# Transformer block stack: fp8-style grouped attention, alibi attention and routed feed-forward layers

A Trainium2 kernel in raw Bass, and a series of changes to it. Each change is traced through the code, then its result is given.

In `attention0`, 16 batches of 8 head groups run as a software pipeline: `pipeline` calls `step(b, g, live, more)` on the tensor, vector, gpsimd and scalar engines, and each call works on groups zero to six lags behind g. The tensor engine projects, transposes, scores and weighs into eight PSUM tensors; the scalar engine copies results out and takes exponentials; the vector engine takes statistics, normalises, finds row maxima and rounds to an fp8 grid; gpsimd computes the scales. Buffers have one, two or eight slots, and counting semaphores order every producer and consumer: a wait for n + 1 means group n is ready, and `reach` guards the reuse of a slot. `bY` holds the output accumulation of a batch in its first half and the transposed input of the next batch in its second half. Routed feed-forward layers and a second attention follow.

## The inputs

The reference program's inputs, by name, type and shape:

~~~text
x: float32 [16, 128, 256]
ctx_2048: float32 [16, 128, 256]
mask_BxS2_bf1: bool [16, 128]
g_xattn: float32 [2]
g_ffn: float32 [2]
L0_xattn_ln_w: float32 [256]
L0_xattn_ln_b: float32 [256]
L0_xattn_wq: float32 [2048, 256]
L0_xattn_wq_scale: float32 []
L0_xattn_q_in_scale: float32 [256]
L0_xattn_wqx: float32 [2048, 256]
L0_xattn_wqx_scale: float32 []
L0_xattn_qx_in_scale: float32 [256]
L0_xattn_wk: float32 [1024, 256]
L0_xattn_wk_scale: float32 []
L0_xattn_k_in_scale: float32 [256]
L0_xattn_wv: float32 [1024, 256]
L0_xattn_wv_scale: float32 []
L0_xattn_v_in_scale: float32 [256]
L0_xattn_w_kv_x: float32 [2048, 256]
L0_xattn_qln_w: float32 [128]
L0_xattn_qln_b: float32 [128]
L0_xattn_kln_w: float32 [128]
L0_xattn_kln_b: float32 [128]
L0_xattn_qxln_w: float32 [128]
L0_xattn_qxln_b: float32 [128]
L0_xattn_kxln_w: float32 [128]
L0_xattn_kxln_b: float32 [128]
L0_xattn_wproj: float32 [256, 4096]
L0_xattn_proj_w_scale: float32 []
L0_xattn_proj_in_scale: float32 []
L0_xattn_proj_smooth: float32 [4096]
L0_ffn_gate_w: float32 [16, 256]
L0_ffn_expert_gate_up: float32 [16, 352, 256]
L0_ffn_expert_down: float32 [16, 256, 176]
L0_ffn_shared_gate_up: float32 [1408, 256]
L0_ffn_shared_down: float32 [256, 704]
L0_ffn_shared_gate_vec: float32 [1, 256]
L1_xattn_Wq: float32 [256, 256]
L1_xattn_Wk: float32 [256, 64]
L1_xattn_Wv: float32 [256, 64]
L1_xattn_Wo: float32 [256, 256]
L1_ffn_gate_w: float32 [8, 256]
L1_ffn_w1: float32 [8, 256, 176]
L1_ffn_w2: float32 [8, 176, 256]
L1_ffn_w3: float32 [8, 256, 176]
L1_ffn_sw1: float32 [256, 176]
L1_ffn_sw2: float32 [176, 256]
L1_ffn_sw3: float32 [256, 176]
~~~

## The kernel

This version passes the check below. Parts that the changes do not touch are left out, as marked.

~~~python
from contextlib import ExitStack
import concourse.bass as bass
from concourse import mybir
F32, BF16, F16 = mybir.dt.float32, mybir.dt.bfloat16, mybir.dt.float16
U16, U8 = mybir.dt.uint16, mybir.dt.uint8
ALU = mybir.AluOpType
ACT = mybir.ActivationFunctionType
AX = mybir.AxisListType.X
P = 128
B, S, D = 16, 128, 256
KT = D // P
G, HPG, DH = 8, 2, 128
NT0, NT1 = 28, 13
E0, K0, E1, K1 = 16, 4, 8, 2
ROUTED_SCALE = 2.5
H1, G1, DH1 = 16, 4, 16
CH = 4
NC = B // CH
EPS = 1e-5
FP8_MAX = 448.0
QS = 2.0 ** -8
WS = 2.0 ** 6
ROUND = 1.5 * 2.0 ** 30
VEC = {}
# ... lines 25 to 27 left out
NVEC = sum(n for _, n in VEC.values())
def reach(eng, sem, value):
    if not isinstance(value, int) or value > 0:
        eng.wait_ge(sem, value)
# ... lines 32 to 35 left out
class Memory:
    def __init__(self, nc, ctx):
        self.nc, self.ctx, self.sems = nc, ctx, []
    def sb(self, name, shape, dt):
        return self.ctx.enter_context(self.nc.sbuf_tensor(name, shape, dt))
    def ps(self, name, shape, dt):
        return self.ctx.enter_context(self.nc.psum_tensor(name, shape, dt))
    def sem(self, name):
        self.sems.append(self.ctx.enter_context(self.nc.semaphore(name)))
        return self.sems[-1]
# ... lines 46 to 48 left out
            def _(pool):
                for sem in self.sems + list(others):
                    pool.sem_clear(sem)
def split_weights(nc, mem, tag, chunks, extra_sync=None, extra_vector=None, extra_pool=None):
    RING = 4
# ... lines 54 to 91 left out
        def _(pool):
            if extra_pool:
                extra_pool(pool)
# ... lines 95 to 118 left out
def attention0(nc, mem, r):
    SCALE = float(DH) ** -0.5
    w4, wkv, wproj, ctxp, x, ident, vec = r["w4"], r["wkvx"], r["wproj"], r["ctx"], r["x"], r["ident"], r["vecs"]
    with ExitStack() as ctx:
        m = Memory(nc, ctx)
# ... lines 124 to 127 left out
        xh = m.sb("xh", [P, D], F32)
        xh2 = m.sb("xh2", [P, D], F32)
        xl = m.sb("xl", [P, KT, S], F32)
        xscaled = m.sb("xscaled", [P, 4, KT, S], BF16)
        xclip = m.sb("xclip", [P, 4, KT, S], F16)
        xq = m.sb("xq", [P, 4, KT, S], F16)
        st = m.sb("st", [P, 6, 6], F32)
        mv = m.sb("mv", [P, 2, 6, 2], F32)
        ve = m.sb("ve", [P, 6], F32)
        negmean = m.sb("negmean", [P, 2], F32)
        rs = m.sb("rs", [P, 2, 6], F32)
        nb = m.sb("nb", [P, 2, 2], F32)
        qn = m.sb("qn", [P, 2, 4, DH], F32)
        kv = m.sb("kv", [P, 8, 4, DH], F32)
        qT = m.sb("qT", [P, 2, 4, S], F32)
        kT = m.sb("kT", [P, 2, 2, S], F32)
        top = m.sb("top", [P, 4], F32)
        ntop = m.sb("ntop", [P, 2, 4], F32)
        prob = m.sb("prob", [P, 2, 4, S], F32)
        total = m.sb("total", [P, 2, 4], F32)
        rtotal = m.sb("rtotal", [P, 4], F32)
        pT = m.sb("pT", [P, 2, 4, S], F32)
        oscaled = m.sb("oscaled", [P, 4, S], BF16)
        oclip = m.sb("oclip", [P, 4, S], F16)
        catq = m.sb("catq", [P, 2, 4, S], F16)
        bq = m.ps("bq", [P, 4, DH], F32)
        bk = m.ps("bk", [P, 4, DH], F32)
        bqT = m.ps("bqT", [P, 4, S], F32)
        bkT = m.ps("bkT", [P, 4, S], F32)
        bS = m.ps("bS", [P, 4, S], F32)
        bP = m.ps("bP", [P, 4, S], F32)
        bO = m.ps("bO", [P, 4, S], F32)
        bY = m.ps("bY", [P, 2, D], F32)
        q_projected, k_projected = m.sem("q_projected"), m.sem("k_projected")
        stats_taken, moments_ready, scales_ready = m.sem("stats_taken"), m.sem("moments_ready"), m.sem("scales_ready")
        ve_ready, rs_ready, negmean_ready = m.sem("ve_ready"), m.sem("rs_ready"), m.sem("negmean_ready")
        q_taken, k_taken = m.sem("q_taken"), m.sem("k_taken")
        q_normed, k_normed = m.sem("q_normed"), m.sem("k_normed")
        q_turned, k_turned = m.sem("q_turned"), m.sem("k_turned")
        qT_ready, kT_ready = m.sem("qT_ready"), m.sem("kT_ready")
        scored, top_found, ntop_ready = m.sem("scored"), m.sem("top_found"), m.sem("ntop_ready")
# ... lines 169 to 175 left out
        waited, pool_waited = m.sem("waited"), m.sem("pool_waited")
        x_scaled, x_clipped, xq_ready = m.sem("x_scaled"), m.sem("x_clipped"), m.sem("xq_ready")
        def n_of(b, off):
            return b * G + off
        def pipeline(eng, step):
            for g in range(G):
                step(0, g, lambda lag, g=g: g >= lag, True)
            with eng.Fori(1, B - 1) as b:
                for g in range(G):
                    step(b, g, lambda lag: True, True)
            for g in range(G):
                step(B - 1, g, lambda lag: True, False)
            for g in range(6):
                step(B, g, lambda lag, g=g: g < lag, False)
        ctx_block = ExitStack()
        block = ctx_block.enter_context(nc.Block())
        @block.tensor
        def _(pe):
            def turn_x(b):
                reach(pe, xl_ready, b)
                pe.wait_ge(xh2_ready, b + 1)
                for k in range(KT):
                    done = nc.tensor.transpose(bY[:, 1, k * P:(k + 1) * P], xh2[:, k * P:(k + 1) * P], ident)
                done.then_inc(x_turned, 1)
            def turn_qk(b, off):
                n, t = n_of(b, off), off % 2
                reach(pe, qT_ready, n)
                pe.wait_ge(q_normed, n + 1)
                for h in range(4):
                    done = nc.tensor.transpose(bqT[:, h, :], qn[:, t, h, :], ident)
                done.then_inc(q_turned, 1)
                reach(pe, kT_ready, n)
                pe.wait_ge(k_normed, n + 1)
                for j in range(2):
                    done = nc.tensor.transpose(bkT[:, j, :], kv[:, off % 8, 2 * j, :], ident)
                done.then_inc(k_turned, 1)
            def project(b, g):
                n = n_of(b, g)
                if g == 0:
                    pe.wait_ge(xq_ready, b + 1)
                reach(pe, q_taken, n)
                for j in range(2):
                    for a in range(KT * 2):
                        k, part = a // 2, a % 2
                        done = nc.tensor.matmul(bq[:, 2 * j:2 * j + 2, :].rearrange("p a b -> p (a b)"),
                                                xq[:, j, k, :], w4[j][part][:, k, g * 256:(g + 1) * 256],
                                                start=(a == 0), stop=(a == 3))
                done.then_inc(q_projected, 1)
                reach(pe, k_taken, n)
                for j in range(2, 4):
                    for a in range(KT * 2):
                        k, part = a // 2, a % 2
                        nc.tensor.matmul(bk[:, j - 2, :], xq[:, j, k, :],
                                         w4[j][part][:, k, g * 128:(g + 1) * 128],
                                         start=(a == 0), stop=(a == 3))
                pairs = [(k, cp, wp) for k in range(KT) for cp, wp in ((0, 0), (0, 1), (1, 0))]
                for a, (k, cp, wp) in enumerate(pairs):
                    done = nc.tensor.matmul(bk[:, 2:4, :].rearrange("p a b -> p (a b)"), ctxp[cp][:, k, b, :],
                                            wkv[wp][:, k, g * 256:(g + 1) * 256],
                                            start=(a == 0), stop=(a == len(pairs) - 1))
                done.then_inc(k_projected, 1)
            def score(b, off):
                n, t = n_of(b, off), off % 2
                reach(pe, exp_done, n)
                pe.wait_ge(qT_ready, n + 1)
                pe.wait_ge(kT_ready, n + 1)
                for h in range(4):
                    done = nc.tensor.matmul(bS[:, h, :], qT[:, t, h, :], kT[:, t, h // HPG, :], start=True, stop=True)
                done.then_inc(scored, 1)
            def turn_p(b, off):
                n, t = n_of(b, off), off % 2
                reach(pe, pT_ready, n)
                pe.wait_ge(p_normed, n + 1)
                pe.wait_ge(p_last_normed, n + 1)
                for h in range(4):
                    done = nc.tensor.transpose(bP[:, h, :], prob[:, t, h, :], ident)
                done.then_inc(p_turned, 1)
            def weigh_v(b, off):
                n, t = n_of(b, off), off % 2
                reach(pe, o_taken, n)
                pe.wait_ge(pT_ready, n + 1)
                for h in range(4):
                    done = nc.tensor.matmul(bO[:, h, :], kv[:, off % 8, 2 * (h // HPG) + 1, :], pT[:, t, h, :],
                                            start=True, stop=True)
                done.then_inc(o_ready, 1)
            def project_out(b, off, more):
                n, t, g = n_of(b, off), off % 2, off % G
                pe.wait_ge(cat_ready, n + 1)
                if g == 0:
                    reach(pe, y_added, b)
                    if more:
                        pe.wait_ge(xl_ready, b + 2)
                for h in range(4):
                    for part in range(2):
                        done = nc.tensor.matmul(bY[:, 0, :], catq[:, t, h, :], wproj[part][:, g, h, :],
                                                start=(g == 0 and h == 0 and part == 0),
                                                stop=(g == G - 1 and h == 3 and part == 1))
                done.then_inc(projected, 1)
            def step(b, g, live, more):
                if live(3):
                    score(b, g - 3)
                if live(4):
                    turn_p(b, g - 4)
                if live(2):
                    turn_qk(b, g - 2)
                if live(6):
                    project_out(b, g - 6, more)
                if more and g == 5:
                    turn_x(b + 1)
                if live(0):
                    project(b, g)
                if live(5):
                    weigh_v(b, g - 5)
            turn_x(0)
            pipeline(pe, step)
        @block.vector
        def _(dve):
            def v(name, i):
                return vec[:, VEC[name][0] + i:VEC[name][0] + i + 1]
            def x_first_stats(b):
                nc.vector.bn_stats(xst[:, 0, :], x[:, b, :]).then_inc(x_stats, 1)
                dve.wait_ge(x_stats, b * 2 + 1)
                dve.sem_inc(waited, 1)
                nc.vector.bn_aggr(xmv[:, 0, :], xst[:, 0, :]).then_inc(x_moments, 1)
            def x_first_norm(b):
                dve.wait_ge(x_rs, b * 2 + 1)
                nc.vector.tensor_scalar(xh[:], x[:, b, :], xmv[:, 0, 0:1], xrs[:, 0, :],
                                        ALU.subtract, ALU.mult).then_inc(xh_ready, 1)
                dve.wait_ge(xh_ready, b + 1)
                nc.vector.bn_stats(xst[:, 1, :], xh[:]).then_inc(x_stats, 1)
                dve.wait_ge(x_stats, b * 2 + 2)
                dve.sem_inc(waited, 1)
                nc.vector.bn_aggr(xmv[:, 1, :], xst[:, 1, :]).then_inc(x_moments, 1)
            def x_second_norm(b):
                dve.wait_ge(x_rs, b * 2 + 2)
                nc.vector.tensor_scalar(xh2[:], xh[:], xmv[:, 1, 0:1], xrs[:, 1, :],
                                        ALU.subtract, ALU.mult).then_inc(xh2_ready, 1)
            def take_x(b):
                reach(dve, x_scaled, b)
                dve.wait_ge(x_turned, b + 1)
                for k in range(KT):
                    done = nc.vector.tensor_scalar(xl[:, k, :], bY[:, 1, k * P:(k + 1) * P], v("ln_w", k), v("ln_b", k),
                                                   ALU.mult, ALU.add)
                done.then_inc(xl_ready, 1)
            def x_clip(b):
                reach(dve, xq_ready, b)
                dve.wait_ge(x_scaled, b + 1)
                nc.vector.tensor_scalar(xclip[:], xscaled[:], FP8_MAX * QS, -FP8_MAX * QS,
                                        ALU.min, ALU.max).then_inc(x_clipped, 1)
            def x_round(b):
                reach(dve, k_projected, n_of(b, 0))
                dve.wait_ge(x_clipped, b + 1)
                nc.vector.tensor_scalar(xq[:].bitcast(U16), xclip[:].bitcast(U16), ROUND, -ROUND,
                                        ALU.add, ALU.add).then_inc(xq_ready, 1)
            def q_stats(b, off):
                n, t = n_of(b, off), off % 2
                reach(dve, moments_ready, n)
                dve.wait_ge(q_taken, n + 1)
                for h in range(4):
                    nc.vector.bn_stats(st[:, h, :], qn[:, t, h, :])
            def k_stats(b, off):
                n = n_of(b, off)
                dve.wait_ge(k_taken, n + 1)
                nc.vector.bn_stats(st[:, 4, :], kv[:, off % 8, 0, :])
                nc.vector.bn_stats(st[:, 5, :], kv[:, off % 8, 2, :]).then_inc(stats_taken, 1)
            def moments(b, off):
                n, t = n_of(b, off), off % 2
                dve.wait_ge(stats_taken, n + 1)
                dve.sem_inc(waited, 1)
                for h in range(6):
                    done = nc.vector.bn_aggr(mv[:, t, h, :], st[:, h, :])
                done.then_inc(moments_ready, 1)
            def norm_q(b, off):
                n, t = n_of(b, off), off % 2
                dve.wait_ge(rs_ready, n + 1)
                for h in range(4):
                    done = nc.vector.tensor_scalar(qn[:, t, h, :], qn[:, t, h, :], mv[:, t, h, 0:1],
                                                   rs[:, t, h:h + 1], ALU.subtract, ALU.mult)
                done.then_inc(q_normed, 1)
            def invert_total(b, off):
                n, t = n_of(b, off), off % 2
                reach(dve, p_normed, n)
                reach(dve, p_last_normed, n)
                dve.wait_ge(exp_done, n + 1)
                nc.vector.reciprocal(rtotal[:], total[:, t, :]).then_inc(rtotal_ready, 1)
            def norm_p(b, off):
                n, t = n_of(b, off), off % 2
                dve.wait_ge(rtotal_ready, n + 1)
                for h in range(3):
                    done = nc.vector.tensor_scalar(prob[:, t, h, :], prob[:, t, h, :], rtotal[:, h:h + 1], None, ALU.mult)
                done.then_inc(p_normed, 1)
            def find_top(b, off):
                n, t = n_of(b, off), off % 2
                reach(dve, ntop_ready, n)
                dve.wait_ge(scored, n + 1)
                nc.vector.tensor_reduce(top[:], bS[:], AX, ALU.max).then_inc(top_found, 1)
            def negate_top(b, off):
                n, t = n_of(b, off), off % 2
                dve.wait_ge(top_found, n + 1)
                nc.vector.tensor_scalar(ntop[:, t, :], top[:], -SCALE, None, ALU.mult).then_inc(ntop_ready, 1)
            def smooth_out(b, off):
                n, g = n_of(b, off), off % G
                reach(dve, o_clipped, n)
                dve.wait_ge(o_ready, n + 1)
                smooth = r["rsmooth"][:, 4 * g:4 * g + 4].unsqueeze(2).broadcast_to([P, 4, S])
                nc.vector.tensor_tensor(oscaled[:], bO[:], smooth, ALU.mult).then_inc(o_taken, 1)
            def clip_out(b, off):
                n = n_of(b, off)
                reach(dve, cat_ready, n)
                dve.wait_ge(o_taken, n + 1)
                nc.vector.tensor_scalar(oclip[:], oscaled[:], FP8_MAX * QS, -FP8_MAX * QS,
                                        ALU.min, ALU.max).then_inc(o_clipped, 1)
            def round_out(b, off):
                n, t = n_of(b, off), off % 2
                reach(dve, projected, n - 1)
                dve.wait_ge(o_clipped, n + 1)
                nc.vector.tensor_scalar(catq[:, t].bitcast(U16), oclip[:].bitcast(U16), ROUND, -ROUND,
                                        ALU.add, ALU.add).then_inc(cat_ready, 1)
            def add_y(b):
                dve.wait_ge(projected, n_of(b, G))
                nc.vector.scalar_tensor_tensor(out=x[:, b, :], in0=bY[:, 0, :], scalar=r["gate"][:, 0:1],
                                               in1=x[:, b, :], op0=ALU.mult, op1=ALU.add).then_inc(y_added, 1)
            def step(b, g, live, more):
                if live(4):
                    invert_total(b, g - 4)
                if live(0) and g == 0:
                    x_round(b)
                if live(4):
                    norm_p(b, g - 4)
                if live(2):
                    norm_q(b, g - 2)
                if live(3):
                    find_top(b, g - 3)
                if more and g == 5:
                    take_x(b + 1)
                if live(6) and g == 5:
                    add_y(b - 1)
                if live(1):
                    q_stats(b, g - 1)
                if live(3):
                    negate_top(b, g - 3)
                if live(1):
                    k_stats(b, g - 1)
                if more and g == 2:
                    x_first_stats(b + 1)
                if live(1):
                    moments(b, g - 1)
                if live(5):
                    smooth_out(b, g - 5)
                if more and g == 3:
                    x_first_norm(b + 1)
                if live(5):
                    clip_out(b, g - 5)
                if more and g == 4:
                    x_second_norm(b + 1)
                if more and g == 7:
                    x_clip(b + 1)
                if live(5):
                    round_out(b, g - 5)
            x_first_stats(0)
            x_first_norm(0)
            x_second_norm(0)
            take_x(0)
            x_clip(0)
            pipeline(dve, step)
        @block.gpsimd
        def _(pool):
            def x_scales(b, i):
                pool.wait_ge(x_moments, b * 2 + i + 1)
                nc.gpsimd.tensor_tensor(xve[:, i, :], xmv[:, i, 1:2], r["eps"][:, 0:1], ALU.add).then_inc(x_ve, 1)
                pool.wait_ge(x_ve, b * 2 + i + 1)
                nc.gpsimd.tensor_tensor(xrs[:, i, :], xve[:, i, :], r["half"][:, 0:1], ALU.pow).then_inc(x_rs, 1)
            def scales(b, off):
                n, t = n_of(b, off), off % 2
                pool.wait_ge(moments_ready, n + 1)
                nc.gpsimd.tensor_tensor(ve[:], mv[:, t, :, 1], r["eps"][:, 0:6], ALU.add).then_inc(ve_ready, 1)
                nc.gpsimd.tensor_scalar(negmean[:], mv[:, t, 4:6, 0], -1.0, None, ALU.mult).then_inc(negmean_ready, 1)
                pool.wait_ge(ve_ready, n + 1)
                nc.gpsimd.tensor_tensor(rs[:, t, :], ve[:], r["half"][:, 0:6], ALU.pow).then_inc(rs_ready, 1)
                pool.wait_ge(negmean_ready, n + 1)
                pool.wait_ge(rs_ready, n + 1)
                nc.gpsimd.tensor_tensor(nb[:, t, :], negmean[:], rs[:, t, 4:6], ALU.mult).then_inc(scales_ready, 1)
                pool.wait_ge(scales_ready, n + 1)
                pool.sem_inc(pool_waited, 1)
                for j in range(2):
                    key = kv[:, off % 8, 2 * j, :]
                    done = nc.gpsimd.tensor_scalar(key, key, rs[:, t, 4 + j:5 + j], nb[:, t, j:j + 1], ALU.mult, ALU.add)
                done.then_inc(k_normed, 1)
            def norm_p_last(b, off):
                n, t = n_of(b, off), off % 2
                pool.wait_ge(rtotal_ready, n + 1)
                pool.sem_inc(pool_waited, 1)
                nc.gpsimd.tensor_scalar(prob[:, t, 3, :], prob[:, t, 3, :], rtotal[:, 3:4], None,
                                        ALU.mult).then_inc(p_last_normed, 1)
            def step(b, g, live, more):
                if live(4):
                    norm_p_last(b, g - 4)
                if live(1):
                    scales(b, g - 1)
                if more and g == 2:
                    x_scales(b + 1, 0)
                if more and g == 3:
                    x_scales(b + 1, 1)
            x_scales(0, 0)
            x_scales(0, 1)
            pipeline(pool, step)
        @block.scalar
        def _(act):
            def v(name, i):
                return vec[:, VEC[name][0] + i:VEC[name][0] + i + 1]
            def x_scale(b):
                reach(act, x_clipped, b)
                act.wait_ge(xl_ready, b + 1)
                for j in range(4):
                    for k in range(KT):
                        done = nc.scalar.activation(xscaled[:, j, k, :], xl[:, k, :], ACT.Copy,
                                                    scale=r["rin"][:, 2 * j + k:2 * j + k + 1])
                done.then_inc(x_scaled, 1)
            def take_qk(b, off):
                n, t = n_of(b, off), off % 2
                reach(act, scored, n - 1)
                act.wait_ge(q_turned, n + 1)
                for j, name in enumerate(("qln", "qxln")):
                    done = nc.scalar.activation(qT[:, t, 2 * j:2 * j + 2, :], bqT[:, 2 * j:2 * j + 2, :], ACT.Identity,
                                                bias=v(name, 1), scale=v(name, 0))
                done.then_inc(qT_ready, 1)
                act.wait_ge(k_turned, n + 1)
                for j, name in enumerate(("kln", "kxln")):
                    done = nc.scalar.activation(kT[:, t, j, :], bkT[:, j, :], ACT.Identity,
                                                bias=v(name, 1), scale=v(name, 0))
                done.then_inc(kT_ready, 1)
            def take_pT(b, off):
                n, t = n_of(b, off), off % 2
                reach(act, o_ready, n - 1)
                act.wait_ge(p_turned, n + 1)
                nc.scalar.copy(pT[:, t], bP[:]).then_inc(pT_ready, 1)
            def take_raw(b, g):
                n, t = n_of(b, g), g % 2
                reach(act, q_turned, n - 1)
                act.wait_ge(q_projected, n + 1)
                nc.scalar.copy(qn[:, t], bq[:]).then_inc(q_taken, 1)
                reach(act, o_ready, n - 7)
                act.wait_ge(k_projected, n + 1)
                nc.scalar.copy(kv[:, g % 8], bk[:]).then_inc(k_taken, 1)
            def exponents(b, off):
                n, t = n_of(b, off), off % 2
                reach(act, p_turned, n - 1)
                act.wait_ge(ntop_ready, n + 1)
                for h in range(4):
                    done = nc.scalar.activation(prob[:, t, h, :], bS[:, h, :], ACT.Exp, bias=ntop[:, t, h:h + 1],
                                                scale=SCALE, accum_out=total[:, t, h:h + 1])
                done.then_inc(exp_done, 1)
            def step(b, g, live, more):
                if live(2):
                    take_qk(b, g - 2)
                if live(4):
                    take_pT(b, g - 4)
                if live(3):
                    exponents(b, g - 3)
                if live(0):
                    take_raw(b, g)
                if more and g == 6:
                    x_scale(b + 1)
            x_scale(0)
            pipeline(act, step)
        ctx_block.close()
        m.clear_sems(r['spent'])
def normalise(nc, r, tag, route=None, chunks=(), load_more=None):
    x, xT, ident = r["x"], r["xT"], r["ident"]
    RING, STAGE, EARLY = 4, 1024, 6
    of_pool = [q for q in range(len(chunks)) if q % 5 == 0 and q > 0]
    of_dve = [q for q in range(len(chunks)) if q not in of_pool]
    with ExitStack() as ctx:
# ... lines 549 to 555 left out
        def staged(q):
# ... lines 557 to 560 left out
            return stage[k % RING][:, 0:n], loaded[k % RING], 16 * (k // RING + 1)
        st = m.sb(f"{tag}_st", [P, B, 6], F32)
        mv = m.sb(f"{tag}_mv", [P, B, 2], F32)
        ve = m.sb(f"{tag}_ve", [P, B], F32)
        rs = m.sb(f"{tag}_rs", [P, B], F32)
# ... lines 566 to 569 left out
        PAIRS = B // 2
        if route:
            E, K, NE = route["experts"], route["picks"], route["columns"]
            NL = route["logits"]
            W = E + 8 - K
# ... lines 575 to 582 left out
            total = m.sb(f"{tag}_total", [P, 3, B], F32)
            score = m.sb(f"{tag}_score", [P, B, W], F32)
            best = m.sb(f"{tag}_best", [P, B, 8], F32)
            rest = m.sb(f"{tag}_rest", [P, B, W], F32)
# ... lines 587 to 612 left out
        def _(pool):
            pool.wait_ge(moments, 1)
            nc.gpsimd.tensor_tensor(ve[:], mv[:, :, 1], r["eps16"][:], ALU.add).then_inc(ve_ready, 1)
            pool.wait_ge(ve_ready, 1)
            nc.gpsimd.tensor_tensor(rs[:], ve[:], r["half"][:, 0:16], ALU.pow).then_inc(rs_ready, 1)
            for i, q in enumerate(of_pool):
# ... lines 619 to 623 left out
                nc.gpsimd.tensor_tensor(chunks[q][2], w, chunks[q][1], ALU.subtract).then_inc(pool_low, 1)
        @block.tensor
        def _(pe):
            def turn(n, u):
                reach(pe, low_ready, n - 1)
                pe.wait_ge(normed, n + 1)
                for j in range(2):
                    for k in range(KT):
                        done = nc.tensor.transpose(bx[u][:, k, j, :], xn[:, u, j, k * P:(k + 1) * P], ident)
                done.then_inc(turned, 1)
            def logits(n, u):
# ... lines 635 to 640 left out
                for q in range(2):
                    for j, (k, a, c) in enumerate(terms):
                        done = nc.tensor.matmul(bl[u][:, q, :], xT[a][:, k, n * 2 + q, :], gw[c][:, k, :],
                                                start=(j == 0), stop=(j == len(terms) - 1))
                done.then_inc(logits_ready, 1)
# ... lines 646 to 648 left out
            if route:
                pe.wait_ge(cw_ready, 1)
                for b in range(B):
                    done = nc.tensor.transpose(bc[b // 8][:, b % 8, :], parts[:, b].rearrange("p a e -> p (a e)"),
                                               r["ident16"])
                done.then_inc(cw_turned, 1)
# ... lines 655 to 682 left out
        def _(dve):
# ... lines 684 to 689 left out
            with dve.Fori(0, B // 4) as i:
                for u in range(4):
                    done = nc.vector.bn_stats(st[:, i * 4 + u, :], x[:, i * 4 + u, :])
                done.then_inc(stats, 1)
            dve.wait_ge(stats, B // 4)
            for b in range(B):
                done = nc.vector.bn_aggr(mv[:, b, :], st[:, b, :])
            done.then_inc(moments, 1)
            for q in of_dve:
# ... lines 699 to 701 left out
            def norm(n, u):
                reach(dve, turned, n - 1)
                for j in range(2):
                    b = n * 2 + j
                    done = nc.vector.tensor_scalar(xn[:, u, j, :], x[:, b, :], mv[:, b, 0:1], rs[:, b].unsqueeze(1),
                                                   ALU.subtract, ALU.mult)
                done.then_inc(normed, 1)
# ... lines 709 to 723 left out
            def over(ap, n):
                return ap.unsqueeze(2).broadcast_to([P, B, n])
            dve.wait_ge(logits_taken, PAIRS)
            nc.vector.memset(score[:], -1.0)
            if route["softmax"]:
                then(nc.vector.tensor_reduce(top[:], logit[:, :, 0:E], AX, ALU.max))
# ... lines 730 to 734 left out
                then(nc.vector.reciprocal(total[:, 1, :], total[:, 0, :]))
                nc.vector.tensor_tensor(score[:, :, 0:E], ex[:, :, 0:E], over(total[:, 1, :], E), ALU.mult)
                then(nc.vector.tensor_scalar(den[:, :, E:NL], ex[:, :, E:NL], 1.0, None, ALU.add))
                then(nc.vector.reciprocal(cw[:, :, E:NL], den[:, :, E:NL]))
# ... lines 739 to 767 left out
def feed_forward(nc, r, tag, NT, route, gu, down, gate, out=None, behind=None):
    x, xT, cwT, sel = r["x"], r["xT"], route["cwT"], route["sel"]
    with ExitStack() as ctx:
# ... lines 771 to 785 left out
        LAG = 2
# ... lines 787 to 789 left out
                def rows(t, part, k):
                    return t[part][:, k, :, :].rearrange("p b s -> p (b s)")[:, bass.ts(c, CH * S)]
# ... lines 792 to 878 left out
        def _(pool):
            if behind:
                behind.split(pool)
def attention1(nc, r, w_next, split_next):
    x, xT, ctxp, ident = r["x"], r["xT"], r["ctx"], r["ident"]
    wq, wk, wv, wo = r["wq1"], r["wk1"], r["wv1"], r["wo1"]
    SCALE = float(DH1) ** -0.5
    NCH = G1
    PIECE = w_next.shape[-1] // B
    assert PIECE * B == w_next.shape[-1]
    with ExitStack() as ctx:
# ... lines 890 to 915 left out
        def pipeline(eng, step):
            def batch(b, u, live_of, more):
                for c in range(NCH):
                    step(b, u, c, live_of(c), more)
            every = lambda c: (lambda lag: True)
            batch(0, 0, lambda c: (lambda lag: c >= lag), True)
            batch(1, 1, lambda c: (lambda lag: c + NCH >= lag), True)
            with eng.Fori(1, B // 2 - 1) as i:
                batch(i * 2, 0, every, True)
                batch(i * 2 + 1, 1, every, True)
            batch(B - 2, 0, every, True)
            batch(B - 1, 1, every, False)
            batch(B, 0, lambda c: (lambda lag: c < lag), False)
            for c in range(3):
                step(B + 1, 1, c, lambda lag, c=c: lag > NCH + c, False)
        def n_of(b, off):
            return b * NCH + off
        @block.tensor
        def _(pe):
# ... lines 935 to 943 left out
            def project_v(b):
# ... lines 945 to 949 left out
                done.then_inc(s["v_projected"], 1)
            def score(b, u, c):
                n = n_of(b, c)
                if c == 0:
                    pe.wait_ge(s["kblock_ready"], b + 1)
                reach(pe, s["sc_ready"], n - 1)
                nc.tensor.matmul(bS[c % 2][:].rearrange("p a b -> p (a b)"), qk[:, u, c // 2, :],
                                 kblock[:, u, c // 2, 4 * (c % 2):4 * (c % 2) + 4, :].rearrange("p a b -> p (a b)"),
                                 start=True, stop=False)
                neg = r["maskneg"][0:1, b, :].unsqueeze(1).broadcast_to([1, 4, S])
                nc.tensor.matmul(bS[c % 2][:], r["ones16"][0:1, :], neg, start=False, stop=True).then_inc(s["scored"], 1)
            def weigh_v(b, u, c):
                n, t, g = n_of(b, c), c % 2, c % NCH
                pe.wait_ge(s["pT_ready"], n + 1)
                if g == 0:
                    reach(pe, s["on_ready"], b)
                for h in range(4):
                    at = (4 * g + h) * DH1
                    done = nc.tensor.matmul(bO[:, at:at + DH1], pT[:, t, h, :],
                                            vv[:, u if c >= 0 else 1 - u, g * DH1:(g + 1) * DH1], start=True, stop=True)
                done.then_inc(s["o_ready"], 1)
            def turn_p(b, c):
                n, t = n_of(b, c), c % 2
                reach(pe, s["pT_ready"], n - 1)
                pe.wait_ge(s["exp_done"], n + 1)
                for h in range(4):
                    done = nc.tensor.transpose(bP[t][:, h, :], prob[:, t, h, :], ident)
                done.then_inc(s["p_turned"], 1)
            def step(b, u, c, live, more):
                if live(0):
                    score(b, u, c)
                if live(3):
                    weigh_v(b, u, c - 3)
                if live(2):
                    turn_p(b, c - 2)
                if more and c == 0:
                    project_qk(b + 1)
                if more and c == 1:
                    project_v(b + 1)
                if live(8) and c == 1:
                    pe.wait_ge(s["oT_ready"], b - 1)
                    for k in range(KT):
                        done = nc.tensor.matmul(bY[:, 1, :], oT[:, k, :], wo[:, k, :], start=(k == 0), stop=(k == KT - 1))
                    done.then_inc(s["y_ready"], 1)
                if live(4) and c == 3:
                    reach(pe, s["y_added"], b - 1)
                    pe.wait_ge(s["on_ready"], b)
                    for k in range(KT):
                        done = nc.tensor.transpose(bY[:, 0, k * P:(k + 1) * P], on[:, k * P:(k + 1) * P], ident)
                    done.then_inc(s["on_turned"], 1)
# ... lines 1000 to 1003 left out
        def _(act):
            def take_qk(b, u):
                reach(act, s["scored"], n_of(b, -NCH))
                act.wait_ge(s["qk_projected"], b + 1)
                nc.scalar.activation(qk[:, u], bqk[:], ACT.Copy, scale=1.0 / WS).then_inc(s["qk_ready"], 1)
            def take_pT(b, c):
                n, t = n_of(b, c), c % 2
                reach(act, s["o_ready"], n - 1)
                act.wait_ge(s["p_turned"], n + 1)
                nc.scalar.copy(pT[:, t], bP[t][:]).then_inc(s["pT_ready"], 1)
            def exponents(b, u, c):
                n, t = n_of(b, c), c % 2
                reach(act, s["p_turned"], n - 1)
                act.wait_ge(s["ntop_ready"], n + 1)
                if c == 0:
                    reach(act, s["rtotal_ready"], b - 1)
                for h in range(4):
                    done = nc.scalar.activation(prob[:, t, h, :], sc[:, t, h, :], ACT.Exp, bias=ntop[:, t, h:h + 1],
                                                accum_out=total[:, u, 4 * c + h:4 * c + h + 1])
                done.then_inc(s["exp_done"], 1)
            def step(b, u, c, live, more):
                if more and c == 1:
                    take_qk(b + 1, 1 - u)
                if live(2):
                    take_pT(b, c - 2)
                if live(0):
                    exponents(b, u, c)
                if live(4) and c == 3:
                    act.wait_ge(s["on_turned"], b)
                    nc.scalar.copy(oT[:].rearrange("p a b -> p (a b)"), bY[:, 0, :]).then_inc(s["oT_ready"], 1)
            take_qk(0, 0)
            pipeline(act, step)
        @block.vector
        def _(dve):
# ... lines 1038 to 1041 left out
            def add_alibi(b, c):
# ... lines 1043 to 1045 left out
                nc.vector.scalar_tensor_tensor(out=sc[:, t], in0=bS[t][:], scalar=SCALE,
                                               in1=r["alibi"][:, 4 * c:4 * c + 4, :],
                                               op0=ALU.mult, op1=ALU.add).then_inc(s["sc_ready"], 1)
            def find_top(b, c):
                n, t = n_of(b, c), c % 2
                dve.wait_ge(s["sc_ready"], n + 1)
                nc.vector.tensor_reduce(top[:], sc[:, t], AX, ALU.max).then_inc(s["top_found"], 1)
                dve.wait_ge(s["top_found"], n + 1)
                nc.vector.tensor_scalar(ntop[:, t, :], top[:], -1.0, None, ALU.mult).then_inc(s["ntop_ready"], 1)
            def divide(b):
# ... lines 1056 to 1058 left out
                nc.vector.tensor_tensor(on[:].rearrange("p (h d) -> p h d", d=DH1),
                                        bO[:, 0:D].rearrange("p (h d) -> p h d", d=DH1),
                                        rtotal[:].unsqueeze(2).broadcast_to([P, H1, DH1]),
                                        ALU.mult).then_inc(s["on_ready"], 1)
            def step(b, u, c, live, more):
                if live(0):
                    add_alibi(b, c)
                if live(4) and c == 1:
                    reach(dve, s["on_ready"], b - 1)
                    dve.wait_ge(s["exp_done"], n_of(b, 0))
                    nc.vector.reciprocal(rtotal[:], total[:, 1 - u, :]).then_inc(s["rtotal_ready"], 1)
                if live(4) and c == 2:
                    divide(b - 1)
                if more and c == 3:
                    take_v(b + 1, 1 - u)
                if live(8) and c == 2:
                    dve.wait_ge(s["y_ready"], b - 1)
                    nc.vector.scalar_tensor_tensor(out=x[:, b - 2, :], in0=bY[:, 1, :], scalar=r["gate"][:, 2:3],
                                                   in1=x[:, b - 2, :], op0=ALU.mult, op1=ALU.add).then_inc(s["y_added"], 1)
                if live(0):
                    find_top(b, c)
# ... lines 1080 to 1113 left out
def program(nc, t, out):
    with ExitStack() as ctx:
# ... lines 1116 to 1129 left out
        def v(name, i=0, n=1):
            return vec[:, VEC[name][0] + i:VEC[name][0] + i + n]
        with ExitStack() as a0:
# ... lines 1133 to 1162 left out
            def load_small(sp):
                sp.dma_start(vec[:], t["vecs"]).then_inc(small, 16)
                sp.dma_start(ident[:], t["ident"]).then_inc(small, 16)
                sp.dma_start(r["headmask"][:], t["headmask"]).then_inc(small, 16)
                sp.dma_start(x[:], t["x"]).then_inc(small, 16)
            def scales(dve, scales_ready):
                dve.wait_ge(small, 64)
                step = [0]
                def then(ins):
                    step[0] += 1
                    ins.then_inc(prep, 1)
                    dve.wait_ge(prep, step[0])
                nc.vector.tensor_copy(ident16[:], ident[:])
                for j in range(4):
                    done = nc.vector.tensor_scalar(inw[:, 2 * j:2 * j + 2], v("in_scale", 2 * j, 2), v("w_scale", j),
                                                   1.0 / QS, ALU.mult, ALU.mult)
                then(done)
                dve.sem_inc(scales_ready, 1)
                then(nc.vector.reciprocal(r["rin"][:], v("in_scale", 0, 8)))
                then(nc.vector.tensor_scalar(r["rin"][:], r["rin"][:], QS, None, ALU.mult))
                then(nc.vector.reciprocal(r["rsmooth"][:], v("smooth", 0, 32)))
                then(nc.vector.tensor_scalar(r["rsmooth"][:], r["rsmooth"][:], QS, None, ALU.mult))
                cross = r["rsmooth"][:].rearrange("p (g s h) -> p g s h", s=2, h=HPG)[:, :, 1, :]
                then(nc.vector.tensor_scalar(cross, cross, 1.0 / WS, None, ALU.mult))
# ... lines 1187 to 1199 left out
                def _(act):
                    nc.scalar.activation(tanhs[:], v("gates", 0, 4), ACT.Tanh).then_inc(tanh_done, 1)
# ... lines 1202 to 1218 left out
        def ffn(mf, tag, NT, weights, gw, NL, E, K, softmax, gate, chunks=(), out=None, behind=None):
            NE = E + 1
# ... lines 1221 to 1229 left out
        def pair(mem, name, shape):
            return [mem.sb(f"{name}_{i}", shape, F16) for i in range(2)]
        def flat2(tile):
            return tile[:].rearrange("p k n -> p (k n)")
# ... lines 1234 to 1263 left out
    def a(name):
        return np.asarray(i[name])
    def rows_in(w, n=None):
        return np.ascontiguousarray(w.reshape(-1, P, w.shape[-1]).transpose(1, 0, 2))
    def cols(v):
        return v.reshape(-1, P).T
    def const(v, n):
        return np.broadcast_to(np.asarray(v, np.float32).reshape(1, n), (P, n))
# ... lines 1272 to 1328 left out
def kernel(**inputs):
# ... lines 1330 to 1334 left out
    t = {n[3:]: nc.dram_tensor(n, v.shape, mybir.dt.from_np(v.dtype), kind="ExternalInput").ap()
         for n, v in arrays.items()}
    out = nc.dram_tensor("out_x", (P, B, D), F32, kind="ExternalOutput").ap()
# ... lines 1338 to 1341 left out
~~~

## The check

Each version is built for the chip and then run in the instruction-level simulator with its race detector on. The run must end, and the outputs must be finite and agree with the reference within bounds. A version can fail by a data race (a PSUM bank conflict among them), a semaphore race, a deadlock, NaN or inf, wrong values, a read of memory that it has not written, or a refusal by the build. The simulator fills memory that was never written with NaN and refuses most reads of bytes that still belong to an earlier tile.

## Change 1, to the kernel above

~~~diff
--- before.py
+++ after.py
@@ -185,7 +185,7 @@
                     step(b, g, lambda lag: True, True)
             for g in range(G):
                 step(B - 1, g, lambda lag: True, False)
-            for g in range(6):
+            for g in range(7):
                 step(B, g, lambda lag, g=g: g < lag, False)
         ctx_block = ExitStack()
         block = ctx_block.enter_context(nc.Block())
@@ -272,20 +272,20 @@
                                                 stop=(g == G - 1 and h == 3 and part == 1))
                 done.then_inc(projected, 1)
             def step(b, g, live, more):
-                if live(3):
-                    score(b, g - 3)
                 if live(4):
-                    turn_p(b, g - 4)
+                    score(b, g - 4)
+                if live(7):
+                    project_out(b, g - 7, more)
+                if more and g == 6:
+                    turn_x(b + 1)
+                if live(5):
+                    turn_p(b, g - 5)
+                if live(6):
+                    weigh_v(b, g - 6)
                 if live(2):
                     turn_qk(b, g - 2)
-                if live(6):
-                    project_out(b, g - 6, more)
-                if more and g == 5:
-                    turn_x(b + 1)
                 if live(0):
                     project(b, g)
-                if live(5):
-                    weigh_v(b, g - 5)
             turn_x(0)
             pipeline(pe, step)
         @block.vector
@@ -419,19 +419,27 @@
                 if more and g == 2:
                     x_first_stats(b + 1)
                 if live(1):
+                    q_stats(b, g - 1)
+                if more and g == 6:
+                    take_x(b + 1)
+                if live(7) and g == 6:
+                    add_y(b - 1)
+                if live(1):
+                    k_stats(b, g - 1)
+                if live(1):
                     moments(b, g - 1)
-                if live(5):
-                    smooth_out(b, g - 5)
+                if live(6):
+                    smooth_out(b, g - 6)
                 if more and g == 3:
                     x_first_norm(b + 1)
-                if live(5):
-                    clip_out(b, g - 5)
                 if more and g == 4:
                     x_second_norm(b + 1)
+                if live(6):
+                    clip_out(b, g - 6)
                 if more and g == 7:
                     x_clip(b + 1)
-                if live(5):
-                    round_out(b, g - 5)
+                if live(6):
+                    round_out(b, g - 6)
             x_first_stats(0)
             x_first_norm(0)
             x_second_norm(0)
@@ -468,8 +476,8 @@
                 nc.gpsimd.tensor_scalar(prob[:, t, 3, :], prob[:, t, 3, :], rtotal[:, 3:4], None,
                                         ALU.mult).then_inc(p_last_normed, 1)
             def step(b, g, live, more):
-                if live(4):
-                    norm_p_last(b, g - 4)
+                if live(5):
+                    norm_p_last(b, g - 5)
                 if live(1):
                     scales(b, g - 1)
                 if more and g == 2:
@@ -526,12 +534,12 @@
                                                 scale=SCALE, accum_out=total[:, t, h:h + 1])
                 done.then_inc(exp_done, 1)
             def step(b, g, live, more):
+                if live(4):
+                    exponents(b, g - 4)
+                if live(5):
+                    take_pT(b, g - 5)
                 if live(2):
                     take_qk(b, g - 2)
-                if live(4):
-                    take_pT(b, g - 4)
-                if live(3):
-                    exponents(b, g - 3)
                 if live(0):
                     take_raw(b, g)
                 if more and g == 6:
~~~

The change adds one drain step, moves score, turn_p, weigh_v, project_out, exponents, take_pT, norm_p_last and smooth_out to clip/round_out one lag later, reorders steps, and adds vector-step calls. Two things are to be checked: whether q_stats, k_stats, take_x and add_y each run exactly once per item, and whether every vector-step wait, such as take_x's on x_turned, is met by an engine not itself waiting on vector.

After the edit the vector step calls `q_stats(b, g - 1)` and `k_stats(b, g - 1)` twice, before and after `x_first_stats(b + 1)`. In step(0, 1), n is 0. The first `q_stats` waits for `q_taken` 1 and writes `st[:, h, :]` for four h with no `then_inc`; `k_stats` fills entries 4 and 5. The second `q_stats` waits only for `q_taken` 1, since `reach(dve, moments_ready, n)` emits nothing at 0. The only wait on `stats_taken` stands later, in `moments`.

So nothing orders the second write of `st` after the first: a data race. Both passes store equal values, so that rewrite alone would not harm a chip. `stats_taken` does rise by two per group, and group 1's wait for 2 is met by group 0.

At the second place, the `add_y(b - 1)` kept at g == 5 waits in step(1, 5) for `projected` 8. That needs `project_out(0, 7)`, which needs `cat_ready` 8, which `round_out` raises at the end of the same vector step. This circle would deadlock, but the race in step(0, 1) is met first.

Verdict: it fails with a data race.

Result: the version failed with a data race.

~~~text
RaceCondition: Single-core race (core 0)
WRITE(st) without proper synchronization with prior op WRITE(st) which is DVE instruction #42, but this WRITE is only synchronized with DVE instructions through #41.
Prior Instruction I-1829 : DVE BNStats wait:S[q_taken]>=1 out=[dt.float32@st_set:[[36, 128], [1, 6]]] in=[dt.float32@qn_set:[[1024, 128], [1, 128]]] 
Current Instruction I-1837 : DVE BNStats wait:S[q_taken]>=1 out=[dt.float32@st_set:[[36, 128], [1, 6]]] in=[dt.float32@qn_set:[[1024, 128], [1, 128]]] 
~~~

## Change 2, to the kernel above

~~~diff
--- before.py
+++ after.py
@@ -185,7 +185,7 @@
                     step(b, g, lambda lag: True, True)
             for g in range(G):
                 step(B - 1, g, lambda lag: True, False)
-            for g in range(6):
+            for g in range(7):
                 step(B, g, lambda lag, g=g: g < lag, False)
         ctx_block = ExitStack()
         block = ctx_block.enter_context(nc.Block())
@@ -272,10 +272,14 @@
                                                 stop=(g == G - 1 and h == 3 and part == 1))
                 done.then_inc(projected, 1)
             def step(b, g, live, more):
-                if live(3):
-                    score(b, g - 3)
                 if live(4):
-                    turn_p(b, g - 4)
+                    score(b, g - 4)
+                if live(5):
+                    turn_p(b, g - 5)
+                if live(7):
+                    project_out(b, g - 7, more)
+                if more and g == 6:
+                    turn_x(b + 1)
                 if live(2):
                     turn_qk(b, g - 2)
                 if live(6):
@@ -396,42 +400,42 @@
                 nc.vector.scalar_tensor_tensor(out=x[:, b, :], in0=bY[:, 0, :], scalar=r["gate"][:, 0:1],
                                                in1=x[:, b, :], op0=ALU.mult, op1=ALU.add).then_inc(y_added, 1)
             def step(b, g, live, more):
-                if live(4):
-                    invert_total(b, g - 4)
+                if live(5):
+                    invert_total(b, g - 5)
                 if live(0) and g == 0:
                     x_round(b)
+                if live(5):
+                    norm_p(b, g - 5)
                 if live(4):
-                    norm_p(b, g - 4)
+                    find_top(b, g - 4)
                 if live(2):
                     norm_q(b, g - 2)
-                if live(3):
-                    find_top(b, g - 3)
-                if more and g == 5:
-                    take_x(b + 1)
-                if live(6) and g == 5:
-                    add_y(b - 1)
-                if live(1):
-                    q_stats(b, g - 1)
-                if live(3):
-                    negate_top(b, g - 3)
-                if live(1):
-                    k_stats(b, g - 1)
+                if live(4):
+                    negate_top(b, g - 4)
                 if more and g == 2:
                     x_first_stats(b + 1)
                 if live(1):
+                    q_stats(b, g - 1)
+                if more and g == 6:
+                    take_x(b + 1)
+                if live(7) and g == 6:
+                    add_y(b - 1)
+                if live(1):
+                    k_stats(b, g - 1)
+                if live(1):
                     moments(b, g - 1)
-                if live(5):
-                    smooth_out(b, g - 5)
+                if live(6):
+                    smooth_out(b, g - 6)
                 if more and g == 3:
                     x_first_norm(b + 1)
-                if live(5):
-                    clip_out(b, g - 5)
                 if more and g == 4:
                     x_second_norm(b + 1)
+                if live(6):
+                    clip_out(b, g - 6)
                 if more and g == 7:
                     x_clip(b + 1)
-                if live(5):
-                    round_out(b, g - 5)
+                if live(6):
+                    round_out(b, g - 6)
             x_first_stats(0)
             x_first_norm(0)
             x_second_norm(0)
@@ -468,8 +472,8 @@
                 nc.gpsimd.tensor_scalar(prob[:, t, 3, :], prob[:, t, 3, :], rtotal[:, 3:4], None,
                                         ALU.mult).then_inc(p_last_normed, 1)
             def step(b, g, live, more):
-                if live(4):
-                    norm_p_last(b, g - 4)
+                if live(5):
+                    norm_p_last(b, g - 5)
                 if live(1):
                     scales(b, g - 1)
                 if more and g == 2:
@@ -526,12 +530,12 @@
                                                 scale=SCALE, accum_out=total[:, t, h:h + 1])
                 done.then_inc(exp_done, 1)
             def step(b, g, live, more):
+                if live(4):
+                    exponents(b, g - 4)
+                if live(5):
+                    take_pT(b, g - 5)
                 if live(2):
                     take_qk(b, g - 2)
-                if live(4):
-                    take_pT(b, g - 4)
-                if live(3):
-                    exponents(b, g - 3)
                 if live(0):
                     take_raw(b, g)
                 if more and g == 6:
~~~

The change adds a drain step, delays the attention stages by one lag on vector, scalar and gpsimd, reorders their calls, and adds calls to the tensor step. Two things are to be checked: whether find_top, norm_q, exponents and take_qk wait on each other without a cycle, and whether project_out and turn_x each run exactly once per item, so that bY, projected and x_turned hold the intended sums and counts.

With s = 8b + g, `score` of group s-4 opens tensor step s; its `exp_done` and `qT_ready` come from scalar steps s-1 and s-2. It releases `find_top`, and `negate_top` then releases `exponents`. `norm_q` needs `rs_ready` from gpsimd step s-1 and releases `turn_qk`, which releases `take_qk`. These four form no circle.

`turn_x(b + 1)` now stands at g == 6 and still at g == 5. `x_turned` is 1 after `turn_x(0)`, 2 after step(0, 5) and 3 after step(0, 6). Both calls wait for `xl_ready` 1 and `xh2_ready` 2, so the second does not wait for `take_x(1)`. In vector step(0, 6), `take_x(1)` waits for `x_turned` 2, which the first call gave; the `scored` 3 seen by `find_top` precedes the second call. Its read of `bY[:, 1, :]` is unordered with the second call's transposes into that 2048-byte bank. The Trainium skill's PSUM page makes this a collision on the chip too if the two overlap in time.

`project_out` is doubled as well; its first repeat falls in step(0, 7), later.

Verdict: it fails with a data race.

Result: the version failed with a data race.

~~~text
PsumBankConflict: PSUM bank conflict (core 0): DVE READ(bY) and the earlier PE WRITE(bY) both use PSUM bank 7, partitions 0-31, and nothing orders them: the earlier instruction is PE instruction #186 and engine DVE is only synchronized with PE instructions through #180. Two engines may not access one 2048-byte PSUM bank within the same 32-partition quadrant at the same time, reads included and whether or not their bytes overlap (here partitions 0-127 on PE and 0-127 on DVE): the bank is one single-ported RAM per partition and the hardware does not arbitrate. On trn2 the NEFF runs to completion and NRT reports TRAINIUM_NC_ERROR_TYPE_PSUM_COLLISION (NRT_EXEC_COMPLETED_WITH_ERR, code 1004), a colliding read can return corrupted data and a colliding Activation or DVE write is mostly dropped; measured for every pairing of a PE write, an Activation read or write and a DVE read or write in one block, clean across quadrants and across banks. Order the two with a semaphore wait, or put them on different banks. (neuron-cc's scheduler fences such pairs, in a pass concourse does not run; Tile serializes the accesses to each PSUM bank.)
[cut]
~~~

## Change 3, to the kernel above

This one passes the check and is taken as given; a later change starts from it.

~~~diff
--- before.py
+++ after.py
@@ -185,7 +185,7 @@
                     step(b, g, lambda lag: True, True)
             for g in range(G):
                 step(B - 1, g, lambda lag: True, False)
-            for g in range(6):
+            for g in range(7):
                 step(B, g, lambda lag, g=g: g < lag, False)
         ctx_block = ExitStack()
         block = ctx_block.enter_context(nc.Block())
~~~

## Change 4, on top of change 3

~~~diff
--- before.py
+++ after.py
@@ -137,7 +137,7 @@
         negmean = m.sb("negmean", [P, 2], F32)
         rs = m.sb("rs", [P, 2, 6], F32)
         nb = m.sb("nb", [P, 2, 2], F32)
-        qn = m.sb("qn", [P, 2, 4, DH], F32)
+        qn = m.sb("qn", [P, 4, 4, DH], F32)
         kv = m.sb("kv", [P, 8, 4, DH], F32)
         qT = m.sb("qT", [P, 2, 4, S], F32)
         kT = m.sb("kT", [P, 2, 2, S], F32)
@@ -202,7 +202,7 @@
                 reach(pe, qT_ready, n)
                 pe.wait_ge(q_normed, n + 1)
                 for h in range(4):
-                    done = nc.tensor.transpose(bqT[:, h, :], qn[:, t, h, :], ident)
+                    done = nc.tensor.transpose(bqT[:, h, :], qn[:, off % 4, h, :], ident)
                 done.then_inc(q_turned, 1)
                 reach(pe, kT_ready, n)
                 pe.wait_ge(k_normed, n + 1)
@@ -254,8 +254,10 @@
                 n, t = n_of(b, off), off % 2
                 reach(pe, o_taken, n)
                 pe.wait_ge(pT_ready, n + 1)
-                for h in range(4):
-                    done = nc.tensor.matmul(bO[:, h, :], kv[:, off % 8, 2 * (h // HPG) + 1, :], pT[:, t, h, :],
+                for j in range(2):
+                    done = nc.tensor.matmul(bO[:, 2 * j:2 * j + 2, :].rearrange("p a b -> p (a b)"),
+                                            kv[:, off % 8, 2 * j + 1, :],
+                                            pT[:, t, 2 * j:2 * j + 2, :].rearrange("p a b -> p (a b)"),
                                             start=True, stop=True)
                 done.then_inc(o_ready, 1)
             def project_out(b, off, more):
@@ -272,20 +274,20 @@
                                                 stop=(g == G - 1 and h == 3 and part == 1))
                 done.then_inc(projected, 1)
             def step(b, g, live, more):
-                if live(3):
-                    score(b, g - 3)
                 if live(4):
-                    turn_p(b, g - 4)
-                if live(2):
-                    turn_qk(b, g - 2)
+                    score(b, g - 4)
                 if live(6):
-                    project_out(b, g - 6, more)
-                if more and g == 5:
+                    weigh_v(b, g - 6)
+                if live(7):
+                    project_out(b, g - 7, more)
+                if more and g == 6:
                     turn_x(b + 1)
                 if live(0):
                     project(b, g)
                 if live(5):
-                    weigh_v(b, g - 5)
+                    turn_p(b, g - 5)
+                if live(2):
+                    turn_qk(b, g - 2)
             turn_x(0)
             pipeline(pe, step)
         @block.vector
@@ -332,7 +334,7 @@
                 reach(dve, moments_ready, n)
                 dve.wait_ge(q_taken, n + 1)
                 for h in range(4):
-                    nc.vector.bn_stats(st[:, h, :], qn[:, t, h, :])
+                    nc.vector.bn_stats(st[:, h, :], qn[:, off % 4, h, :])
             def k_stats(b, off):
                 n = n_of(b, off)
                 dve.wait_ge(k_taken, n + 1)
@@ -349,7 +351,7 @@
                 n, t = n_of(b, off), off % 2
                 dve.wait_ge(rs_ready, n + 1)
                 for h in range(4):
-                    done = nc.vector.tensor_scalar(qn[:, t, h, :], qn[:, t, h, :], mv[:, t, h, 0:1],
+                    done = nc.vector.tensor_scalar(qn[:, off % 4, h, :], qn[:, off % 4, h, :], mv[:, t, h, 0:1],
                                                    rs[:, t, h:h + 1], ALU.subtract, ALU.mult)
                 done.then_inc(q_normed, 1)
             def invert_total(b, off):
@@ -468,8 +470,8 @@
                 nc.gpsimd.tensor_scalar(prob[:, t, 3, :], prob[:, t, 3, :], rtotal[:, 3:4], None,
                                         ALU.mult).then_inc(p_last_normed, 1)
             def step(b, g, live, more):
-                if live(4):
-                    norm_p_last(b, g - 4)
+                if live(5):
+                    norm_p_last(b, g - 5)
                 if live(1):
                     scales(b, g - 1)
                 if more and g == 2:
@@ -511,9 +513,9 @@
                 nc.scalar.copy(pT[:, t], bP[:]).then_inc(pT_ready, 1)
             def take_raw(b, g):
                 n, t = n_of(b, g), g % 2
-                reach(act, q_turned, n - 1)
+                reach(act, q_turned, n - 3)
                 act.wait_ge(q_projected, n + 1)
-                nc.scalar.copy(qn[:, t], bq[:]).then_inc(q_taken, 1)
+                nc.scalar.copy(qn[:, g % 4], bq[:]).then_inc(q_taken, 1)
                 reach(act, o_ready, n - 7)
                 act.wait_ge(k_projected, n + 1)
                 nc.scalar.copy(kv[:, g % 8], bk[:]).then_inc(k_taken, 1)
@@ -526,14 +528,14 @@
                                                 scale=SCALE, accum_out=total[:, t, h:h + 1])
                 done.then_inc(exp_done, 1)
             def step(b, g, live, more):
+                if live(4):
+                    exponents(b, g - 4)
+                if live(5):
+                    take_pT(b, g - 5)
+                if live(0):
+                    take_raw(b, g)
                 if live(2):
                     take_qk(b, g - 2)
-                if live(4):
-                    take_pT(b, g - 4)
-                if live(3):
-                    exponents(b, g - 3)
-                if live(0):
-                    take_raw(b, g)
                 if more and g == 6:
                     x_scale(b + 1)
             x_scale(0)
~~~

The change gives qn four slots, merges weigh_v's matmuls in pairs, delays several tensor, scalar and gpsimd stages by one lag, and reorders the tensor and scalar steps. Two things are to be checked: whether each qn slot is free under take_raw's wait on q_turned at n - 3, and whether the vector step's find_top, smooth_out, take_x and add_y can get their semaphores from the delayed tensor step without a cycle.

`off % 4` equals n % 4 because G is 8, so writer and readers name one `qn` slot. `take_raw` of group n overwrites group n-4, and `reach(act, q_turned, n - 3)` holds it until `turn_qk` of n-4 is done, which waited for `q_normed` n-3. The slot is free. `mv` keeps two slots: in vector step s = 8b + g, `find_top` of s-3 waits on a score that stands behind `norm_q` and `scales` of s-3, before `moments` of s-1 overwrites their slot.

`find_top` in vector step s needs the first call of tensor step s+1. Tensor step s needs `norm_p` of s-5 from vector step s-1 and `norm_q` of s-2, called before `find_top`. `smooth_out` of s-5 needs `weigh_v`, second in tensor step s+1, fed by `turn_p` of s-5 in tensor step s.

At g == 5, `take_x` and `add_y` need tensor step g == 6, where `project_out(b, -1)` and `turn_x` use `cat_ready` and `xh2_ready` from vector step g == 4. `project_out(b, 0)` at g == 7 waits for `y_added` b and, where `more`, `xl_ready` b+2, so both reads of `bY` come first. Tensor step(16, 6) raises `projected` to 128 for the last `add_y`. No circle remains.

Verdict: it passes the check.

Result: the version passed the check.

## Change 5, on top of change 4

~~~diff
--- before.py
+++ after.py
@@ -137,7 +137,7 @@
         negmean = m.sb("negmean", [P, 2], F32)
         rs = m.sb("rs", [P, 2, 6], F32)
         nb = m.sb("nb", [P, 2, 2], F32)
-        qn = m.sb("qn", [P, 4, 4, DH], F32)
+        qn = m.sb("qn", [P, 2, 4, DH], F32)
         kv = m.sb("kv", [P, 8, 4, DH], F32)
         qT = m.sb("qT", [P, 2, 4, S], F32)
         kT = m.sb("kT", [P, 2, 2, S], F32)
@@ -202,7 +202,7 @@
                 reach(pe, qT_ready, n)
                 pe.wait_ge(q_normed, n + 1)
                 for h in range(4):
-                    done = nc.tensor.transpose(bqT[:, h, :], qn[:, off % 4, h, :], ident)
+                    done = nc.tensor.transpose(bqT[:, h, :], qn[:, t, h, :], ident)
                 done.then_inc(q_turned, 1)
                 reach(pe, kT_ready, n)
                 pe.wait_ge(k_normed, n + 1)
@@ -254,10 +254,8 @@
                 n, t = n_of(b, off), off % 2
                 reach(pe, o_taken, n)
                 pe.wait_ge(pT_ready, n + 1)
-                for j in range(2):
-                    done = nc.tensor.matmul(bO[:, 2 * j:2 * j + 2, :].rearrange("p a b -> p (a b)"),
-                                            kv[:, off % 8, 2 * j + 1, :],
-                                            pT[:, t, 2 * j:2 * j + 2, :].rearrange("p a b -> p (a b)"),
+                for h in range(4):
+                    done = nc.tensor.matmul(bO[:, h, :], kv[:, off % 8, 2 * (h // HPG) + 1, :], pT[:, t, h, :],
                                             start=True, stop=True)
                 done.then_inc(o_ready, 1)
             def project_out(b, off, more):
@@ -276,18 +274,18 @@
             def step(b, g, live, more):
                 if live(4):
                     score(b, g - 4)
-                if live(6):
-                    weigh_v(b, g - 6)
+                if live(5):
+                    turn_p(b, g - 5)
                 if live(7):
                     project_out(b, g - 7, more)
                 if more and g == 6:
                     turn_x(b + 1)
+                if live(2):
+                    turn_qk(b, g - 2)
+                if live(6):
+                    weigh_v(b, g - 6)
                 if live(0):
                     project(b, g)
-                if live(5):
-                    turn_p(b, g - 5)
-                if live(2):
-                    turn_qk(b, g - 2)
             turn_x(0)
             pipeline(pe, step)
         @block.vector
@@ -334,7 +332,7 @@
                 reach(dve, moments_ready, n)
                 dve.wait_ge(q_taken, n + 1)
                 for h in range(4):
-                    nc.vector.bn_stats(st[:, h, :], qn[:, off % 4, h, :])
+                    nc.vector.bn_stats(st[:, h, :], qn[:, t, h, :])
             def k_stats(b, off):
                 n = n_of(b, off)
                 dve.wait_ge(k_taken, n + 1)
@@ -351,7 +349,7 @@
                 n, t = n_of(b, off), off % 2
                 dve.wait_ge(rs_ready, n + 1)
                 for h in range(4):
-                    done = nc.vector.tensor_scalar(qn[:, off % 4, h, :], qn[:, off % 4, h, :], mv[:, t, h, 0:1],
+                    done = nc.vector.tensor_scalar(qn[:, t, h, :], qn[:, t, h, :], mv[:, t, h, 0:1],
                                                    rs[:, t, h:h + 1], ALU.subtract, ALU.mult)
                 done.then_inc(q_normed, 1)
             def invert_total(b, off):
@@ -398,42 +396,42 @@
                 nc.vector.scalar_tensor_tensor(out=x[:, b, :], in0=bY[:, 0, :], scalar=r["gate"][:, 0:1],
                                                in1=x[:, b, :], op0=ALU.mult, op1=ALU.add).then_inc(y_added, 1)
             def step(b, g, live, more):
-                if live(4):
-                    invert_total(b, g - 4)
+                if live(5):
+                    invert_total(b, g - 5)
                 if live(0) and g == 0:
                     x_round(b)
+                if live(5):
+                    norm_p(b, g - 5)
                 if live(4):
-                    norm_p(b, g - 4)
+                    find_top(b, g - 4)
                 if live(2):
                     norm_q(b, g - 2)
-                if live(3):
-                    find_top(b, g - 3)
-                if more and g == 5:
-                    take_x(b + 1)
-                if live(6) and g == 5:
-                    add_y(b - 1)
-                if live(1):
-                    q_stats(b, g - 1)
-                if live(3):
-                    negate_top(b, g - 3)
-                if live(1):
-                    k_stats(b, g - 1)
+                if live(4):
+                    negate_top(b, g - 4)
                 if more and g == 2:
                     x_first_stats(b + 1)
                 if live(1):
+                    q_stats(b, g - 1)
+                if more and g == 6:
+                    take_x(b + 1)
+                if live(7) and g == 6:
+                    add_y(b - 1)
+                if live(1):
+                    k_stats(b, g - 1)
+                if live(1):
                     moments(b, g - 1)
-                if live(5):
-                    smooth_out(b, g - 5)
+                if live(6):
+                    smooth_out(b, g - 6)
                 if more and g == 3:
                     x_first_norm(b + 1)
-                if live(5):
-                    clip_out(b, g - 5)
                 if more and g == 4:
                     x_second_norm(b + 1)
+                if live(6):
+                    clip_out(b, g - 6)
                 if more and g == 7:
                     x_clip(b + 1)
-                if live(5):
-                    round_out(b, g - 5)
+                if live(6):
+                    round_out(b, g - 6)
             x_first_stats(0)
             x_first_norm(0)
             x_second_norm(0)
@@ -513,9 +511,9 @@
                 nc.scalar.copy(pT[:, t], bP[:]).then_inc(pT_ready, 1)
             def take_raw(b, g):
                 n, t = n_of(b, g), g % 2
-                reach(act, q_turned, n - 3)
+                reach(act, q_turned, n - 1)
                 act.wait_ge(q_projected, n + 1)
-                nc.scalar.copy(qn[:, g % 4], bq[:]).then_inc(q_taken, 1)
+                nc.scalar.copy(qn[:, t], bq[:]).then_inc(q_taken, 1)
                 reach(act, o_ready, n - 7)
                 act.wait_ge(k_projected, n + 1)
                 nc.scalar.copy(kv[:, g % 8], bk[:]).then_inc(k_taken, 1)
@@ -532,10 +530,10 @@
                     exponents(b, g - 4)
                 if live(5):
                     take_pT(b, g - 5)
+                if live(2):
+                    take_qk(b, g - 2)
                 if live(0):
                     take_raw(b, g)
-                if live(2):
-                    take_qk(b, g - 2)
                 if more and g == 6:
                     x_scale(b + 1)
             x_scale(0)
~~~

The change returns qn to two slots and weigh_v to four matmuls, reorders the tensor and scalar steps, and moves the vector step's later stages one lag back. Two things are to be checked: whether find_top, norm_q, turn_qk and take_raw's wait on q_turned at n - 1 can proceed without a cycle, and whether turn_x, take_x and add_y at g == 6 fall between two accumulations of project_out in bY.

Let s = 8b + g. Tensor step s opens with `score` of s-4, whose `exp_done` and `qT_ready` come from scalar steps s-1 and s-2; that serves `find_top`. `turn_p` of s-5 follows `invert_total` and `norm_p`, which stand ahead of `find_top` in vector step s. `norm_q` of s-2 has `rs_ready` from gpsimd step s-1 and releases `turn_qk`. `project` of s needs `q_taken` s from scalar step s-1. `take_raw` of s waits for `q_turned` s-1, raised by `turn_qk` of s-2 ahead of `project`. No circle forms, and that wait proves the two-slot `qn` entry of group s-2 has been read. `q_stats` of s-1 waits for `take_raw` of s-1, which stands behind `turn_qk` of s-3 and so behind `norm_q` and `scales` of s-3, before `moments` of s-1 overwrites their `mv` slot.

`bY` is one 2048-byte bank. In tensor step(b, 6), `project_out(b, -1)` issues group 7 with `stop`, then `turn_x(b + 1)` follows; the skill's TensorE page has matmuls complete in program order. `take_x` waits for `x_turned` b+2 and `add_y(b - 1)`, called after it, for `projected` 8b. The next accumulation starts in step(b, 7) and waits for `y_added` b and, where `more`, `xl_ready` b+2. Both reads fall between two accumulations; step(16, 6) serves the last batch.

Verdict: it passes the check.

Result: the version passed the check.
